# A change to a kernel

A Trainium2 kernel in raw Bass. Each change is traced through the code before it is run; then its result is given, and at the end why.

## The inputs

From the reference program:

~~~python
kernel_name = 'mk_xattn_ffn_d4_seqx_r8_5ffce7'
~~~

The reference program's inputs, by name, type and shape:

~~~text
x: float32 [8, 256, 128]
ctx_1024: float32 [8, 256, 128]
mask_Bx1xSxS2_ik1: int32 [8, 1, 256, 256]
mask_Bx1x1xS2_if1: int32 [8, 1, 1, 256]
mask_1x1xSxS2_fk1: float32 [1, 1, 256, 256]
L0_xattn_igate_kernel: float32 [384, 4]
L0_xattn_igate_bias: float32 [4]
L0_xattn_fgate_kernel: float32 [384, 4]
L0_xattn_fgate_bias: float32 [4]
L0_xattn_rms_scale: float32 [32]
L0_ffn_clip_x: float32 [1]
L0_ffn_clip_down: float32 [1]
L0_ffn_w_gate: float32 [352, 128]
L0_ffn_w_up: float32 [352, 128]
L0_ffn_w_down: float32 [128, 352]
L1_xattn_W_out: float32 [128, 128]
L1_xattn_b_out: float32 [128]
L1_ffn_w_gate: float32 [384, 128]
L1_ffn_w_up: float32 [384, 128]
L1_ffn_w_down: float32 [128, 384]
L2_xattn_Wv: float32 [8, 8]
L2_xattn_Wk: float32 [8, 8]
L2_xattn_Wq: float32 [8, 8]
L2_xattn_Wo: float32 [128, 128]
L2_xattn_bo: float32 [128]
L2_ffn_Wqkv: float32 [6, 128, 3072]
L2_ffn_q_scale: float32 [6, 64]
L2_ffn_k_scale: float32 [6, 64]
L2_ffn_Wo: float32 [6, 1024, 128]
L2_ffn_ln_g: float32 [6, 128]
L2_ffn_ln_b: float32 [6, 128]
L2_ffn_W1: float32 [6, 128, 682]
L2_ffn_b1: float32 [6, 682]
L2_ffn_W2: float32 [6, 341, 128]
L2_ffn_b2: float32 [6, 128]
L3_xattn_wq: float32 [128, 128]
L3_xattn_bq: float32 [128]
L3_xattn_wk: float32 [128, 128]
L3_xattn_bk: float32 [128]
L3_xattn_wv: float32 [128, 128]
L3_xattn_bv: float32 [128]
L3_xattn_wo: float32 [128, 128]
L3_xattn_bo: float32 [128]
L3_ffn_ln1_w: float32 [128]
L3_ffn_ln1_b: float32 [128]
L3_ffn_ln2_w: float32 [128]
L3_ffn_ln2_b: float32 [128]
L3_ffn_conv_w: float32 [128, 1, 3]
L3_ffn_attn_w: float32 [128, 384]
L3_ffn_proj_w: float32 [128, 128]
L3_ffn_router_w: float32 [128, 4]
L3_ffn_expert_wv: float32 [4, 128, 1024]
L3_ffn_expert_proj: float32 [4, 512, 128]
~~~

## The kernel

This version passes the check below. Parts that the changes do not touch are left out, as marked.

~~~python
from contextlib import ExitStack
import numpy as np
import concourse.bass as bass
from concourse import mybir
ALU = mybir.AluOpType
ACT = mybir.ActivationFunctionType
F32 = mybir.dt.float32
BF16 = mybir.dt.bfloat16
I32 = mybir.dt.int32
AX = mybir.AxisListType
P = 128
B, S, E = 8, 256, 128
# ... lines 13 to 17 left out
class Steps:
    def __init__(self, eng, sem, base=0):
        self.eng, self.sem, self.base, self.n = eng, sem, base, 0
    def then(self, ins):
        self.n += 1
        ins.then_inc(self.sem, 1)
        self.eng.wait_ge(self.sem, self.base + self.n)
# ... lines 25 to 28 left out
def run_stage(nc, names, body):
    with ExitStack() as ctx:
        handles = [ctx.enter_context(nc.semaphore(f"{n}_{nc.next_id()}")) for n in names]
        body(*handles)
        nums = sorted(h.num for h in handles)
        first = nums[0]
        for n, after in zip(nums, nums[1:] + [None]):
            if after != n + 1:
                nc.gpsimd.sem_clear(range(first, n + 1))
                first = after
        nc.all_engine_barrier()
# ... lines 40 to 66 left out
def layer_norm(nc, C, HT, gain=None, shift=None, src=None):
    src = C.XT if src is None else src
# ... lines 69 to 160 left out
def mlstm_gates(nc, C, G):
    def body(loaded, projected, u_split, exp_ready, own, w_ready, softplus_ready, lf_ready, lf_turned, cs_ready, cs_turned, M_ready, M_turned, m_ready, floor_ready):
        with ExitStack() as s:
# ... lines 164 to 179 left out
            GV = bankG[:, 0:NT * 2 * L0_NH].rearrange("p (t g) -> p t g", t=NT)
# ... lines 181 to 274 left out
def mlstm_heads(nc, C, G):
    NH, HD = L0_NH, L0_HD
# ... lines 277 to 281 left out
            sel = sb("sel", [NH, NH, P])
# ... lines 283 to 286 left out
            VA = sb("VA", [P, 2, NH, HD + 1])
# ... lines 288 to 303 left out
                    def values(h):
                        pe.wait_ge(c_ready, b * NH + (h + 1))
                        nc.tensor.matmul(bankO[:, h * 33:(h + 1) * 33], cT[:, h, 0:P], VA[:, 0, h, :], start=True, stop=True, skip_group_check=True)
                        nc.tensor.matmul(bankO[:, (4 + h) * 33:(5 + h) * 33], cT[:, h, P:2 * P], VA[:, 0, h, :], start=True, stop=False, skip_group_check=True)
                        return nc.tensor.matmul(bankO[:, (4 + h) * 33:(5 + h) * 33], cT[:, h, 2 * P:3 * P], VA[:, 1, h, :], start=False, stop=True, skip_group_check=True)
# ... lines 309 to 386 left out
    G = Core()
    with ExitStack() as s:
        sb = sbuf(nc, s)
        G.query_exponent = sb("query_exponent", [L0_NH, TOK])
        G.em_col, G.key_factor, G.query_factor, G.key_exponent = (sb(n, [P, NT * L0_NH]) for n in ("em_col", "key_factor", "query_factor", "key_exponent"))
# ... lines 392 to 529 left out
            mx, am, mt, rem = sb("mx", [P, 1]), sb("am", [P, 1]), sb("mt", [P, 3]), sb("rem", [P, 1])
# ... lines 531 to 570 left out
        sb = sbuf(nc, s)
# ... lines 572 to 578 left out
NH, HD = 16, 8
NG = NH // 2
STACK = [(0, 3, 0, 0), (3, 2, 1, 0), (5, 1, 2, 0)]
ROWS = 6 * HD
def split_parts(nc, C, A, QT, KT):
    def body(hi, rest1, mid, rest2, lo, stored):
        with ExitStack() as s:
            sb = sbuf(nc, s)
            parts = sb("parts", [P, 2, 3, TOK], BF16)
# ... lines 588 to 590 left out
            def _(act):
                for n, src in enumerate((QT, KT)):
                    nc.scalar.activation(parts[:, n, 0, :], src[:, :], ACT.Copy).then_inc(hi, 1)
                for n in range(2):
                    act.wait_ge(rest1, n + 1)
                    nc.scalar.activation(parts[:, n, 1, :], rest[:, n, :], ACT.Copy).then_inc(mid, 1)
                for n in range(2):
                    act.wait_ge(rest2, n + 1)
                    nc.scalar.activation(parts[:, n, 2, :], rest[:, n, :], ACT.Copy).then_inc(lo, 1)
            @block.vector
            def _(dve):
                for n, src in enumerate((QT, KT)):
                    dve.wait_ge(hi, n + 1)
                    nc.vector.tensor_tensor(rest[:, n, :], src[:, :], parts[:, n, 0, :], ALU.subtract).then_inc(rest1, 1)
                for n in range(2):
                    dve.wait_ge(mid, n + 1)
                    nc.vector.tensor_tensor(rest[:, n, :], rest[:, n, :], parts[:, n, 1, :], ALU.subtract).then_inc(rest2, 1)
            @block.sync
            def _(sp):
                for k, done in enumerate((hi, mid, lo)):
                    for n in range(2):
                        sp.wait_ge(done, n + 1)
                        sp.dma_start(C.qk_parts[n, k, :, :], parts[:, n, k, :]).then_inc(stored, 16)
                sp.wait_ge(stored, 96)
# ... lines 615 to 814 stand in the diff
            sb = sbuf(nc, s)
            mi = sb("mi", [P, B, 2, S], I32)
            wo_rows = sb("wo_rows", [P, E])
            block = s.enter_context(nc.Block())
            @block.sync
            def _(sp):
                sp.dma_start(mi[:, :, :, :], C.i["mask_Bx1xSxS2_ik1"].rearrange("b o (t p) k -> p (b o) t k", p=P)).then_inc(loaded, 16)
                sp.dma_start(wo_rows[:, :], C.i["L1_xattn_W_out"]).then_inc(loaded, 16)
                sp.dma_start(A.bo_t[:, :], C.i["L1_xattn_b_out"].unsqueeze(1)).then_inc(loaded, 16)
# ... lines 824 to 847 left out
def l1_xattn(nc, C):
    layer_norm(nc, C, C.HT)
    split_parts(nc, C, None, C.HT, C.CT)
    A = Core()
    with ExitStack() as s:
        sb = sbuf(nc, s)
        A.MQ, A.MK = sb("MQ", [P, B, 2, S], BF16), sb("MK", [P, B, 2, S], BF16)
        A.wo_t, A.bo_t = sb("wo_t", [P, E]), sb("bo_t", [P, 1])
        VA = sb("VA", [P, NT, NH * (HD + 1)])
        A.VA, A.VA4 = VA, VA[:, :, :].rearrange("p n (h e) -> p n h e", h=NH)
        l1_prepare(nc, C, A)
        A.wo, A.bo = A.wo_t[:, :], A.bo_t[:, :]
        A.scale = float(E) ** -0.5
        A.key_mask = None
        MQf, MKf = A.MQ[:, :, :, :].rearrange("p b t s -> p (b t s)"), A.MK[:, :, :, :].rearrange("p b t s -> p (b t s)")
        A.masks = [(lambda b: MQf[:, bass.ds(b * (2 * S), 2 * S)], lambda b: MKf[:, bass.ds(b * (2 * S), 2 * S)])]
# ... lines 864 to 896 left out
def l2_prepare(nc, C, A):
    def body(loaded, spread, rep_ready, rep_kept, mask_made, stored, own):
        with ExitStack() as s:
# ... lines 900 to 920 left out
            def _(dve):
                dve.wait_ge(loaded, 16 * 7)
                nc.vector.tensor_scalar(mb[:, :], mi[:, :], 0, -1e20, ALU.is_equal, ALU.mult).then_inc(mask_made, 1)
                for n in range(3):
                    last = nc.vector.tensor_copy(w8r[:, n, :, :], w8[:, n, :].unsqueeze(1).to_broadcast([HD, NH, HD]))
# ... lines 926 to 933 left out
            def _(pe):
# ... lines 935 to 937 left out
                nc.tensor.transpose(C.ps[0][:, P:2 * P], wo_rows[:, :], C.ident[:, :]).then_inc(rep_ready, 1)
    run_stage(nc, ["loaded", "spread", "rep_ready", "rep_kept", "mask_made", "stored", "own"], body)
def l2_xattn(nc, C):
    layer_norm(nc, C, C.HT)
    A = Core()
    with ExitStack() as s:
        sb = sbuf(nc, s)
        A.bd = sb("bd", [P, 3, P])
        A.wo_t, A.bo_t = sb("wo_t", [P, E]), sb("bo_t", [P, 1])
        VA = sb("VA", [P, NT, NH * (HD + 1)])
        A.VA, A.VA4 = VA, VA[:, :, :].rearrange("p n (h e) -> p n h e", h=NH)
        l2_prepare(nc, C, A)
        A.w = {"q": A.bd[:, 0, :], "k": A.bd[:, 1, :], "v": A.bd[:, 2, :]}
        A.qk_bias = {"q": (0.0, 1.0), "k": (0.0, 1.0)}
        A.v_bias = None
        with ExitStack() as s2:
            A.QT, A.KT = sbuf(nc, s2)("QT", [P, TOK]), sbuf(nc, s2)("KT", [P, TOK])
            project_qkv(nc, C, A, None)
# ... lines 956 to 962 stand in the diff
    def body(loaded, made, turned, own):
        with ExitStack() as s:
            sb = sbuf(nc, s)
            mf, r = sb("mf", [P, 2, S]), sb("mr", [P, 2, S])
            block = s.enter_context(nc.Block())
            @block.sync
            def _(sp):
# ... lines 970 to 972 left out
                for n, name in enumerate("qko"):
                    sp.dma_start(A.bt[:, n:n + 1], C.i[f"L3_xattn_b{name}"].unsqueeze(1)).then_inc(loaded, 16)
                sp.dma_start(A.v_bias[:, :], C.i["L3_xattn_bv"].unsqueeze(0).to_broadcast([P, E])).then_inc(loaded, 16)
# ... lines 976 to 997 left out
def l3_xattn(nc, C):
    layer_norm(nc, C, C.HT)
    A = Core()
    with ExitStack() as s:
        sb = sbuf(nc, s)
        A.wt, A.bt, A.v_bias = sb("w_qkvo", [P, 4, E]), sb("b_qko", [P, 3]), sb("v_bias", [P, E])
        A.MQ, A.MK = sb("MQ3", [P, 3, 2, S], BF16), sb("MK3", [P, 3, 2, S], BF16)
        VA = sb("VA", [P, NT, NH * (HD + 1)])
        A.VA, A.VA4 = VA, VA[:, :, :].rearrange("p n (h e) -> p n h e", h=NH)
        l3x_prepare(nc, C, A)
        A.w = {"q": A.wt[:, 0, :], "k": A.wt[:, 1, :], "v": A.wt[:, 2, :]}
        A.qk_bias = {"q": (A.bt[:, 0:1], float(HD) ** -0.5), "k": (A.bt[:, 1:2], 1.0)}
# ... lines 1010 to 1013 left out
        A.wo, A.bo = A.wt[:, 3, :], A.bt[:, 2:3]
        A.scale = 1.0
        A.key_mask = None
        A.masks = [(lambda b, k=k: A.MQ[:, k, :, :].rearrange("p t s -> p (t s)"), lambda b, k=k: A.MK[:, k, :, :].rearrange("p t s -> p (t s)")) for k in range(3)]
# ... lines 1018 to 1059 left out
def l1_ffn_body(nc, C, F):
    N3 = 3 * TOK
    def body(xmax, spread, x_ready, gu_ready, gu_kept, sig_in, sig_out, o_int, y_ready, added, own):
        with ExitStack() as s:
            sb = sbuf(nc, s)
            U, G, SG = sb("U", [P, 3, TOK]), sb("G", [P, 3, TOK]), sb("SG", [P, 3, TOK])
# ... lines 1066 to 1166 left out
KW = WIN + P
# ... lines 1168 to 1170 left out
def local_attention(nc, C, L, layer):
    def body(loaded, tables, xs_ready, f_full, f_free, t1_ready, swapped, t2_ready, n2_summed, n2_ready, root_ready, rot_ready, s_ready, e_ready, x_ready, t_ready, pt_kept, o_ready,
             o_kept, w_full, w_free, v_moved, own_b, own_f, own_a, own_t):
        with ExitStack() as s:
# ... lines 1175 to 1179 left out
            TB = sb("TB", [P, 2, 2, LD])
# ... lines 1181 to 1217 left out
            def _(pe):
# ... lines 1219 to 1265 left out
                def values(u, c, first):
                    J, p = u
                    pe.wait_ge(pt_kept, J * 4 + (c + 1))
                    if not (first and c == 0):
                        pe.wait_ge(o_kept, J * 4 + c)
                    for k in range(4):
                        h = 4 * c + k
                        out = bankO[:, k * (LD + 1):(k + 1) * (LD + 1)]
                        mm = nc.tensor.matmul(out, pO[:, c % 2, k, :], VV[:, p, h, :], start=True, stop=(p == 0), skip_group_check=True)
                        if p == 1:
                            mm = nc.tensor.matmul(out, pP[:, c % 2, k, :], VP[:, h, :], start=False, stop=True, skip_group_check=True)
                    mm.then_inc(o_ready, 1)
# ... lines 1278 to 1285 left out
                def project(J):
                    pe.wait_ge(w_free, J * 3 + 2)
                    for g in range(8):
                        mm = nc.tensor.matmul(bankW[:, 0:P], Wo[:, g, :], oT[:, g, :], start=(g == 0), stop=(g == 7))
                    mm.then_inc(w_full, 1)
                def steps(bk, fr, batches, moved, first=False, before=True):
# ... lines 1292 to 1310 left out
                    values(bk, 1, False)
                    scores(bk, 3, moved)
                    turn_p(bk, 2)
                    turn_o(bk, 0, not before)
# ... lines 1315 to 1325 stand in the diff
                with pe.Fori(1, B - 1) as b:
                    steps((b * 2, 0), (b * 2 + 1, 1), b + 1, None)
                    steps((b * 2 + 1, 1), (b * 2 + 2, 0), b + 2, b + 1)
                steps((2 * B - 2, 0), (2 * B - 1, 1), B, None)
                steps((2 * B - 1, 1), None, None, B)
                project(2 * B - 1)
            @block.vector
            def _(dve):
# ... lines 1334 to 1336 left out
                nc.vector.memset(lnb[:, :], 0.5 * SH * float(np.log(2.0))).then_inc(own_t, 1)
                dve.wait_ge(loaded, 16 * 12)
                for p in range(2):
                    nc.vector.tensor_tensor(TA[:, p, :, :], base[:, 0, p, :, :], scl[:, :, :], ALU.mult)
                    last = nc.vector.tensor_tensor(TB[:, p, :, :], base[:, 1, p, :, :], scw[:, :, :], ALU.mult)
                last.then_inc(tables, 1)
                def shift(b, first):
# ... lines 1344 to 1346 left out
                    nc.vector.tensor_copy(xs[64:P, 1:S], C.XT[64:P, bass.ds(b * S, S - 1)]).then_inc(xs_ready, 1)
                def front_a(u, half):
                    J, p = u
                    H = slice(HH * half, HH * half + HH)
                    dve.wait_ge(f_free, J * FRONT_ROUNDS + (2 * half + 2))
                    nc.vector.tensor_reduce(n2[:, half, :, :], sq[:, :, H, :], AX.X, ALU.add).then_inc(n2_summed, 1)
                    nc.vector.tensor_tensor(t1[:, :, H, :], qk[:, :, H, :], TA[:, p, :, :].unsqueeze(2).to_broadcast([P, 2, HH, LD]), ALU.mult).then_inc(t1_ready, 1)
                    dve.wait_ge(n2_summed, J * 2 + (half + 1))
                    nc.vector.tensor_scalar(n2[:, half, :, :], n2[:, half, :, :], 1e-24, None, ALU.max).then_inc(n2_ready, 1)
                def front_scale(u, half, st):
                    J, p = u
                    H = slice(HH * half, HH * half + HH)
                    x = rt[:, half, :, :]
                    dve.wait_ge(root_ready, J * 2 + (half + 1))
                    dve.wait_ge(n2_ready, J * 2 + (half + 1))
                    st.then(nc.vector.tensor_tensor(x, n2[:, half, :, :], ry2[:, half, :, :], ALU.mult))
                    st.then(nc.vector.tensor_scalar(x, x, -0.5, 1.5, ALU.mult, ALU.add))
                    st.then(nc.vector.tensor_tensor(x, x, ry[:, half, :, :], ALU.mult))
                    dve.wait_ge(t2_ready, J * 2 + (half + 1))
                    nc.vector.tensor_tensor(t1[:, :, H, :], t1[:, :, H, :], x.unsqueeze(3).to_broadcast([P, 2, HH, LD]), ALU.mult).then_inc(rot_ready, 1)
                def centre(u, c, st):
# ... lines 1368 to 1373 left out
                    for hh in range(2):
                        last = nc.vector.tensor_tensor(e[:, c % 2, hh, :, :], v[:, hh, :, :], mx[:, c % 2, hh, :].unsqueeze(2).to_broadcast([P, 2, KW]), ALU.subtract)
                    last.then_inc(e_ready, 1)
                def normalise(u, c, st):
                    J, p = u
                    dve.wait_ge(o_ready, J * 4 + (c + 1))
                    v = bankO[:, 0:4 * (LD + 1)].rearrange("p (k d) -> p k d", k=4)
                    st.then(nc.vector.reciprocal(rec[:, :], v[:, :, LD]))
                    nc.vector.tensor_tensor(ob[:, 4 * c:4 * c + 4, :], v[:, :, 0:LD], rec[:, :].unsqueeze(2).to_broadcast([P, 4, LD]), ALU.mult).then_inc(o_kept, 1)
                def residual(J):
                    dve.wait_ge(w_full, J * 3 + 3)
                    x = C.XT[:, bass.ds(J * P, P)] if not isinstance(J, int) else C.XT[:, J * P:(J + 1) * P]
                    nc.vector.tensor_tensor(x, x, bankW[:, 0:P], ALU.add).then_inc(w_free, 1)
                def steps(bk, fr, batch=None, first=False, prev=True):
# ... lines 1388 to 1400 left out
                    if fr is not None:
                        front_a(fr, 0)
                    if prev:
                        residual(bk[0] - 1)
                    normalise(bk, 0, sb_)
# ... lines 1406 to 1415 stand in the diff
                        front_scale(fr, 1, st)
                    assert sb_.n == 8
                dve.wait_ge(tables, 1)
                steps(None, (0, 0), 0, True)
# ... lines 1420 to 1446 left out
            def _(act):
                nc.scalar.preload_act_table_set(LN_EXP)
                act.wait_ge(own_t, 1)
                def keep_front(u, r, first):
# ... lines 1451 to 1468 left out
                    else:
                        kind, half = r % 2, (r - 6) // 2
                        G = slice(4 * half, 4 * half + 4)
# ... lines 1472 to 1480 left out
                def weights(u, c):
                    J, p = u
                    act.wait_ge(e_ready, J * 4 + (c + 1))
                    v = e[:, c % 2, :, :, :].rearrange("p a x k -> p (a x k)")
                    nc.scalar.activation(v, v, ACT.Exp, scale=8.0).then_inc(x_ready, 1)
# ... lines 1486 to 1497 left out
                def steps(bk, fr, first=False):
# ... lines 1499 to 1515 left out
                    if fr is not None:
                        root(fr, 0)
                    f(2)
                    weights(bk, 2)
                    f(3)
                    keep_p(bk, 2)
                    keep_o(bk, 0)
# ... lines 1523 to 1534 stand in the diff
                    steps((b * 2 + 1, 1), (b * 2 + 2, 0))
                steps((2 * B - 2, 0), (2 * B - 1, 1))
                steps((2 * B - 1, 1), None)
    run_stage(nc, ["loaded", "tables", "xs_ready", "f_full", "f_free", "t1_ready", "swapped", "t2_ready", "n2_summed", "n2_ready", "root_ready", "rot_ready", "s_ready", "e_ready", "x_ready", "t_ready",
                   "pt_kept", "o_ready", "o_kept", "w_full", "w_free", "v_moved", "own_b", "own_f", "own_a", "own_t"], body)
def geglu_prepare(nc, C, L, layer):
    def body(loaded):
        with nc.Block() as block:
            @block.sync
            def _(sp):
                one = lambda name: C.i[f"L2_ffn_{name}"][bass.ds(layer, 1)]
                sp.dma_start(L.W1[:, :], one("W1").rearrange("o p n -> p (o n)")).then_inc(loaded, 16)
                for t, (i0, n) in enumerate(FIT):
                    sp.dma_start(L.W2[0:n, t, :], one("W2")[:, i0:i0 + n, :].rearrange("o p n -> p (o n)")).then_inc(loaded, 16)
                    for a in range(2):
                        sp.dma_start(L.b1[0:n, a, t:t + 1], one("b1")[:, a * FI + i0:a * FI + i0 + n].rearrange("o p -> p o")).then_inc(loaded, 16)
                for k, name in enumerate(("b2", "ln_g", "ln_b")):
                    sp.dma_start(L.cols[:, k:k + 1], one(name).rearrange("o p -> p o")).then_inc(loaded, 16)
                sp.wait_ge(loaded, 16 * 13)
            @block.vector
            def _(dve):
                v = lambda t: t[64:P, :].rearrange("p (b s) -> p b s", b=B)
                nc.vector.memset(v(L.XS)[:, :, 0:1], 0.0)
                nc.vector.tensor_copy(L.XS[0:64, :], C.XT[0:64, :])
                nc.vector.tensor_copy(v(L.XS)[:, :, 1:S], v(C.XT)[:, :, 0:S - 1])
# ... lines 1560 to 1607 left out
        sb = sbuf(nc, s)
# ... lines 1609 to 1613 left out
        layer_norm(nc, C, C.XT, src=L.X0)
# ... lines 1615 to 1620 left out
def keep_input(nc, C, X0, columns=()):
    def body(kept, loaded):
        with nc.Block() as block:
            @block.sync
            def _(sp):
                for dst, src in columns:
                    sp.dma_start(dst, src.unsqueeze(1)).then_inc(loaded, 16)
                if columns:
                    sp.wait_ge(loaded, 16 * len(columns))
            @block.vector
            def _(dve):
                nc.vector.tensor_copy(X0[:, :], C.XT[:, :]).then_inc(kept, 1)
    run_stage(nc, ["kept", "loaded"], body)
def add_input(nc, C, X0):
    def body(added):
        with nc.Block() as block:
            @block.vector
            def _(dve):
                nc.vector.tensor_tensor(C.XT[:, :], C.XT[:, :], X0[:, :], ALU.add).then_inc(added, 1)
    run_stage(nc, ["added"], body)
def rotary_tables():
    half = np.arange(0, LD, 2, dtype=np.float32)
# ... lines 1643 to 1836 left out
def l3_ffn(nc, C):
    with ExitStack() as s0:
# ... lines 1839 to 1841 left out
        layer_norm(nc, C, C.XT, src=X0)
        layer_norm(nc, C, C.HT, gain=cols[:, 0:1], shift=cols[:, 1:2])
        A = Core()
        with ExitStack() as s:
# ... lines 1846 to 1849 left out
            VA = sb("VA", [P, NT, NH * (HD + 1)])
# ... lines 1851 to 1860 left out
        layer_norm(nc, C, C.HT, gain=cols[:, 2:3], shift=cols[:, 3:4])
# ... lines 1862 to 1873 left out
def causal_masks():
    hidden = np.where(np.arange(S)[None, :] > np.arange(S)[:, None], NEG, 0.0)
    rows = lambda m: np.ascontiguousarray(m.reshape(2, P, S).transpose(1, 0, 2))
    return rows(hidden), rows(hidden.T)
def program(nc, ins, consts, out, stages):
    C = Core()
    C.i, C.c, C.out = ins, consts, out
    with ExitStack() as ctx:
        def sb(name, shape, dt=F32):
            return ctx.enter_context(nc.sbuf_tensor(name, shape, dt))
        C.psum = ctx.enter_context(nc.psum_tensor("psum", [P, 8, 512], F32))
        C.ps = [C.psum[:, n, :] for n in range(8)]
        C.ident = sb("ident", [P, P])
        C.identb = sb("identb", [P, P], BF16)
        C.mean_w = sb("mean_w", [P, P])
        C.eps = sb("eps", [P, 1])
        C.one = sb("one", [P, 1])
        C.XT = sb("XT", [P, TOK])
        C.CT = sb("CT", [P, TOK])
        C.CN = sb("CN", [P, NT, E])
        C.HT = sb("HT", [P, TOK])
        C.qk_parts = nc.dram_tensor("qk_parts", (2, 3, P, TOK), BF16, kind="Internal").ap()
        C.key_bias = nc.dram_tensor("key_bias", (B, S), BF16, kind="Internal").ap()
        load_inputs(nc, C)
        for stage in stages:
# ... lines 1899 to 1904 stand in the diff
    key, query = np.arange(P)[:, None], np.arange(P)[None, :]
    return {
        "ident": ident, "identb": ident.astype(bf16),
# ... lines 1908 to 1913 stand in the diff
    }
def build(nc, inputs, stages):
    arrays, ins, consts = {}, {}, {}
    for group, values in ((ins, inputs), (consts, constants())):
        for name, a in values.items():
            a = np.ascontiguousarray(a)
# ... lines 1920 to 1928 left out
    arrays, _ = build(nc, {name: np.asarray(a) for name, a in inputs.items()}, range(len(STAGES)))
    r = run_bass_kernel_spmd(nc, [arrays], core_ids=[0])
    return np.asarray(r.results[0]["out_0_dram"])
~~~

## The check

Each version is built for the chip and then run in the instruction-level simulator with its race detector on. The run must end, and the outputs must be finite and agree with the reference within bounds. A version can fail by a data race, a semaphore race, a deadlock, NaN or inf, wrong values, a read of memory that it has not written, or a refusal by the build. The simulator fills memory that was never written with NaN and refuses most reads of bytes that still belong to an earlier tile.

## Change 1, to the kernel above

~~~diff
--- before.py
+++ after.py
@@ -615,200 +615,245 @@
     run_stage(nc, ["hi", "rest1", "mid", "rest2", "lo", "stored"], body)
 def attend(nc, C, A):
     KR = ROWS + (1 if A.key_mask is not None else 0)
-    LOADS = 24 + (2 if A.key_mask is not None else 0)
-    def body(stacked0, stacked1, sel_in, ones_set, v_staged, a_ready, a_max, nm_ready, nm_turned, nm_kept, b_ready, p_ready, pv_done,
-             o_normed, o_turned, oT_kept, y_ready, added, own):
-        stacked = (stacked0, stacked1)
+    LOADS = 4 * sum(n for _, n, _, _ in STACK) + (2 if A.key_mask is not None else 0)
+    VW = 32
+    HG = NG // 2
+    def body(stacked00, stacked01, stacked10, stacked11, consts_in, ones_set, v_staged, a_ready, a_max, nm_ready, nm_turned, nm_kept, b_ready, p_ready, pv_done,
+             o_kept, o_placed, o_normed, y_ready, added, own):
+        stacked = ((stacked00, stacked01), (stacked10, stacked11))
         with ExitStack() as s:
             sb = sbuf(nc, s)
             QS, KS = sb("QS", [P, 2, NG, S], BF16), sb("KS", [P, 2, NG, S], BF16)
             sel = sb("selm", [P, NH, P], BF16)
-            VB = sb("VB", [P, 2, 2, NH, HD + 1])
+            place = sb("place", [P, 4, 2, P])
+            VB = sb("VB", [P, 2, 2, NH, VW])
             mx = sb("mx", [P, 2, NH])
             nm = sb("nm", [P, 2, 2, 4, NH], BF16)
             nr = sb("nr", [P, 2, NH])
             NMT = sb("NMT", [P, 2, S], BF16)
             PT = sb("PT", [P, 2, 2, 2, S])
-            rec = sb("rec", [P, 2, NH])
-            o = sb("oatt", [P, 2, NH, HD])
+            OH = sb("o_heads", [P, 2, 2, S])
+            rec = sb("rec", [P, S])
             oT = sb("oT", [P, S])
             block = s.enter_context(nc.Block())
             bankA = C.ps[0:2]
-            bankB = (C.ps[2:4], C.ps[4:6])
+            bankB = (C.psum[:, 2:4, :], C.psum[:, 4:6, :])
             bankO, bankT = C.ps[6], C.ps[7]
             NMP = bankA[0][:, 0:S // 2].bitcast(BF16)
-            O = bankO[:, 0:288].rearrange("p (t h e) -> p t h e", t=2, h=NH)
             @block.sync
             def _(sp):
                 for r in (0, 64):
-                    sp.dma_start(sel[r:r + 48, :, :], C.c["max_rows"]).then_inc(sel_in, 16)
+                    sp.dma_start(sel[r:r + 48, :, :], C.c["max_rows"]).then_inc(consts_in, 16)
+                sp.dma_start(place[:, :, :, :], C.c["head_places"]).then_inc(consts_in, 16)
                 sp.wait_ge(ones_set, 2)
-                def load(t, p):
+                def load(t, p, half):
+                    done = stacked[p][half]
+                    G = slice(half * HG, half * HG + HG)
                     for s0, n, qp, kp in STACK:
                         for hh in range(2):
-                            src = C.qk_parts[0, qp, :, bass.ds(t * S, S)].rearrange("(g x d) t -> x d g t", x=2, d=HD)[hh]
+                            rows = slice(64 * hh + HD * s0, 64 * hh + HD * (s0 + n))
+                            parts = lambda w: C.qk_parts[w, :, :, bass.ds(t * S, S)].rearrange("k (g x d) t -> x k d g t", x=2, d=HD)[hh][:, :, G, :]
                             for k in range(n):
-                                r = 64 * hh + HD * (s0 + k)
-                                sp.dma_start(QS[r:r + HD, p, :, :], src).then_inc(stacked[p], 16)
-                                srck = C.qk_parts[1, kp + k, :, bass.ds(t * S, S)].rearrange("(g x d) t -> x d g t", x=2, d=HD)[hh]
-                                sp.dma_start(KS[r:r + HD, p, :, :], srck).then_inc(stacked[p], 16)
+                                sp.dma_start(QS[rows.start + HD * k:rows.start + HD * (k + 1), p, G, :], parts(0)[qp]).then_inc(done, 16)
+                                sp.dma_start(KS[rows.start + HD * k:rows.start + HD * (k + 1), p, G, :], parts(1)[kp + k]).then_inc(done, 16)
                     if A.key_mask is not None:
                         for hh in range(2):
-                            sp.dma_start(KS[64 * hh + ROWS:64 * hh + ROWS + 1, p, :, :], A.key_mask(t)).then_inc(stacked[p], 16)
+                            sp.dma_start(KS[64 * hh + ROWS:64 * hh + ROWS + 1, p, G, :], A.key_mask(t)).then_inc(done, 16)
                 for p in range(2):
-                    load(p, p)
+                    for half in range(2):
+                        load(p, p, half)
                 with sp.Fori(0, B // 2 - 1) as i:
                     for p in range(2):
-                        sp.wait_ge(b_ready, i * 16 + 8 * (p + 1))
-                        load(i * 2 + (2 + p), p)
+                        for half in range(2):
+                            sp.wait_ge(b_ready, i * 16 + (8 * p + 4 * half + 4))
+                            load(i * 2 + (2 + p), p, half)
             @block.gpsimd
             def _(pool):
+                def stage(n, p):
+                    for t in range(2):
+                        nc.gpsimd.tensor_copy(VB[:, p, t, :, 0:HD + 1], A.VA[:, bass.ds(n * 2 + t, 1), :].rearrange("p o (h e) -> p (o h) e", h=NH)).then_inc(v_staged, 1)
+                pool.wait_ge(ones_set, 2)
                 for p in range(2):
-                    nc.gpsimd.tensor_copy(VB[:, p, :, :, :].rearrange("p t h e -> p t (h e)"), A.VA[:, 2 * p:2 * p + 2, :]).then_inc(v_staged, 1)
+                    stage(p, p)
                 with pool.Fori(0, B // 2 - 1) as i:
                     for p in range(2):
                         pool.wait_ge(pv_done, i * 16 + 8 * (p + 1))
-                        nc.gpsimd.tensor_copy(VB[:, p, :, :, :].rearrange("p t h e -> p t (h e)"), A.VA[:, bass.ds(i * 4 + (4 + 2 * p), 2), :]).then_inc(v_staged, 1)
+                        stage(i * 2 + (2 + p), p)
             @block.tensor
             def _(pe):
-                pe.wait_ge(sel_in, 32)
+                pe.wait_ge(consts_in, 48)
                 NM = len(A.masks) if A.masks else 0
-                with pe.Fori(0, B // 2) as i:
-                    def pass_a(p, h):
-                        if not (p == 0 and h < 2):
-                            pe.wait_ge(a_max, i * 32 + (16 * p + h - 1))
-                        r = slice(64 * (h % 2), 64 * (h % 2) + KR)
+                def pass_a(n, p, h):
+                    if h % (2 * HG) == 0:
+                        half = h // (2 * HG)
+                        pe.wait_ge(stacked[p][half], loads_due(n, p))
+                    if not (isinstance(n, int) and n == 0 and h < 2):
+                        pe.wait_ge(a_max, n * NH + (h - 1))
+                    r = slice(64 * (h % 2), 64 * (h % 2) + KR)
+                    for t in range(2):
+                        out = bankA[h % 2][:, t * S:(t + 1) * S]
+                        mm = nc.tensor.matmul(out, QS[r, p, h // 2, t * P:(t + 1) * P], KS[r, p, h // 2, :], start=(t == 0), stop=(NM == 0), skip_group_check=True)
+                    for k in range(NM):
+                        mm = nc.tensor.matmul(bankA[h % 2][:, :], C.identb[:, :], A.masks[k][0](n), start=False, stop=(k == NM - 1), skip_group_check=True)
+                    mm.then_inc(a_ready, 1)
+                def loads_due(n, p):
+                    return (n - p) * (8 * LOADS) + 16 * LOADS
+                def pass_b(n, p, sl):
+                    if not (isinstance(n, int) and n == 0 and sl < 2):
+                        pe.wait_ge(p_ready, n * 8 + (sl - 1))
+                    for x in range(2):
+                        h = 2 * sl + x
+                        r = slice(64 * x, 64 * x + KR)
+                        bank = bankB[sl % 2][:, x, :]
                         for t in range(2):
-                            out = bankA[h % 2][:, t * S:(t + 1) * S]
-                            mm = nc.tensor.matmul(out, QS[r, p, h // 2, t * P:(t + 1) * P], KS[r, p, h // 2, :], start=(t == 0), stop=(NM == 0), skip_group_check=True)
+                            nc.tensor.matmul(bank[:, t * S:(t + 1) * S], KS[r, p, sl, t * P:(t + 1) * P], QS[r, p, sl, :], start=(t == 0), stop=False, skip_group_check=True)
                         for k in range(NM):
-                            mm = nc.tensor.matmul(bankA[h % 2][:, :], C.identb[:, :], A.masks[k][0](i * 2 + p), start=False, stop=(k == NM - 1), skip_group_check=True)
-                        mm.then_inc(a_ready, 1)
-                    def pass_b(p, sl):
-                        if sl >= 2:
-                            pe.wait_ge(p_ready, i * 16 + (8 * p + sl - 1))
+                            nc.tensor.matmul(bank, C.identb[:, :], A.masks[k][1](n), start=False, stop=False, skip_group_check=True)
+                        for t in range(2):
+                            mm = nc.tensor.matmul(bank[:, t * S:(t + 1) * S], sel[64 * x:64 * x + 48, h, :], NMT[64 * x:64 * x + 48, p, :], start=False, stop=True, skip_group_check=True)
+                    mm.then_inc(b_ready, 1)
+                def values(n, p, sl):
+                    pe.wait_ge(p_ready, n * 8 + (sl + 1))
+                    if sl == 0:
+                        pe.wait_ge(v_staged, n * 2 + 2)
+                    if sl % 4 == 0 and not (isinstance(n, int) and n == 0 and sl == 0):
+                        pe.wait_ge(o_kept, n * 2 + sl // 4)
+                    for kt in range(2):
                         for x in range(2):
                             h = 2 * sl + x
-                            r = slice(64 * x, 64 * x + KR)
-                            bank = bankB[sl % 2][x]
-                            for t in range(2):
-                                out = bank[:, t * S:(t + 1) * S]
-                                nc.tensor.matmul(out, KS[r, p, sl, t * P:(t + 1) * P], QS[r, p, sl, :], start=(t == 0), stop=False, skip_group_check=True)
-                            for k in range(NM):
-                                nc.tensor.matmul(bank[:, :], C.identb[:, :], A.masks[k][1](i * 2 + p), start=False, stop=False, skip_group_check=True)
-                            for t in range(2):
-                                mm = nc.tensor.matmul(bank[:, t * S:(t + 1) * S], sel[64 * x:64 * x + 48, h, :], NMT[64 * x:64 * x + 48, p, :], start=False, stop=True, skip_group_check=True)
-                        mm.then_inc(b_ready, 1)
-                    def values(p, sl):
-                        pe.wait_ge(p_ready, i * 16 + (8 * p + sl + 1))
-                        for x in range(2):
-                            h = 2 * sl + x
-                            for t in range(2):
-                                for kt in range(2):
-                                    mm = nc.tensor.matmul(bankO[:, t * 144 + h * 9:t * 144 + h * 9 + 9], PT[:, sl % 2, x, kt, t * P:(t + 1) * P], VB[:, p, kt, h, :], start=(kt == 0), stop=(kt == 1), skip_group_check=True)
-                        mm.then_inc(pv_done, 1)
-                    def turn_max(p):
-                        pe.wait_ge(nm_ready, i * 2 + (p + 1))
-                        for t in range(2):
-                            mm = nc.tensor.transpose(NMP[:, t * P:(t + 1) * P], nm[:, t, :, :, :].rearrange("p a k h -> p (a k h)"), C.identb[:, :])
-                        mm.then_inc(nm_turned, 1)
-                        pe.wait_ge(nm_kept, i * 2 + (p + 1))
-                    def turn_out(p):
-                        pe.wait_ge(o_normed, i * 2 + (p + 1))
-                        for t in range(2):
-                            mm = nc.tensor.transpose(bankT[:, t * P:(t + 1) * P], o[:, t, :, :].rearrange("p h d -> p (h d)"), C.ident[:, :])
-                        mm.then_inc(o_turned, 1)
-                    def project(p):
-                        pe.wait_ge(oT_kept, i * 2 + (p + 1))
-                        nc.tensor.matmul(bankT[:, S:2 * S], A.wo, oT[:, :], start=True, stop=True, skip_group_check=True).then_inc(y_ready, 1)
-                    pe.wait_ge(stacked[0], i * (16 * LOADS) + 16 * LOADS)
-                    for h in range(NH):
-                        pass_a(0, h)
-                    turn_max(0)
-                    pe.wait_ge(stacked[1], i * (16 * LOADS) + 16 * LOADS)
-                    pe.wait_ge(v_staged, i * 2 + 1)
+                            out = bankO[VW * (h % 4):VW * (h % 4 + 1), (h // 4 % 2) * S:(h // 4 % 2 + 1) * S]
+                            mm = nc.tensor.matmul(out, VB[:, p, kt, h, :], PT[:, sl % 2, x, kt, :], start=(kt == 0), stop=(kt == 1), skip_group_check=True)
+                    mm.then_inc(pv_done, 1)
+                def turn_max(n):
+                    pe.wait_ge(nm_ready, n + 1)
+                    for t in range(2):
+                        mm = nc.tensor.transpose(NMP[:, t * P:(t + 1) * P], nm[:, t, :, :, :].rearrange("p a k h -> p (a k h)"), C.identb[:, :])
+                    mm.then_inc(nm_turned, 1)
+                def place_out(n):
+                    pe.wait_ge(o_kept, n * 2 + 2)
+                    if not (isinstance(n, int) and n == 0):
+                        pe.wait_ge(added, n)
+                    for k in range(2):
+                        for g in range(4):
+                            mm = nc.tensor.matmul(bankT[:, k * S:(k + 1) * S], place[:, g, k, :], OH[:, g // 2, g % 2, :], start=(g == 0), stop=(g == 3), skip_group_check=True)
+                    mm.then_inc(o_placed, 1)
+                def project(n):
+                    pe.wait_ge(o_normed, n + 1)
+                    nc.tensor.matmul(bankT[:, 0:S], A.wo, oT[:, :], start=True, stop=True, skip_group_check=True).then_inc(y_ready, 1)
+                def batch(n, p, after, before):
+                    pe.wait_ge(nm_kept, n + 1)
                     for sl in range(8):
-                        pass_a(1, 2 * sl)
-                        pass_b(0, sl)
-                        pass_a(1, 2 * sl + 1)
+                        pass_b(n, p, sl)
+                        if after is not None:
+                            pass_a(after, 1 - p, 2 * sl)
+                            pass_a(after, 1 - p, 2 * sl + 1)
+                        if sl == 1 and before:
+                            place_out(n - 1)
+                        if sl == 3 and before:
+                            project(n - 1)
                         if sl >= 1:
-                            values(0, sl - 1)
-                    values(0, 7)
-                    turn_max(1)
-                    turn_out(0)
-                    pe.wait_ge(v_staged, i * 2 + 2)
-                    for sl in range(8):
-                        pass_b(1, sl)
-                        if sl == 2:
-                            project(0)
-                        if sl >= 1:
-                            values(1, sl - 1)
-                    values(1, 7)
-                    turn_out(1)
-                    project(1)
+                            values(n, p, sl - 1)
+                    values(n, p, 7)
+                    if after is not None:
+                        turn_max(after)
+                for h in range(NH):
+                    pass_a(0, 0, h)
+                turn_max(0)
+                batch(0, 0, 1, False)
+                batch(1, 1, 2, True)
+                with pe.Fori(1, B // 2 - 1) as i:
+                    batch(i * 2, 0, i * 2 + 1, True)
+                    batch(i * 2 + 1, 1, i * 2 + 2, True)
+                batch(B - 2, 0, B - 1, True)
+                batch(B - 1, 1, None, True)
+                place_out(B - 1)
+                project(B - 1)
             @block.vector
             def _(dve):
                 nc.vector.memset(QS[32:64, :, :, :], 1.0)
                 nc.vector.memset(QS[96:128, :, :, :], 1.0).then_inc(ones_set, 1)
+                nc.vector.memset(VB[:, :, :, :, :], 0.0)
                 nc.vector.memset(KS[32:64, :, :, :], 1.0)
                 nc.vector.memset(KS[96:128, :, :, :], 1.0).then_inc(ones_set, 1)
                 nc.vector.memset(nm[:, :, :, :, :], 0.0)
-                with dve.Fori(0, B // 2) as i:
-                    st = Steps(dve, own, i * 12)
-                    def maxima(p):
-                        for h in range(NH):
-                            dve.wait_ge(a_ready, i * 32 + (16 * p + h + 1))
-                            nc.vector.tensor_reduce(mx[:, :, h], bankA[h % 2][:, :].rearrange("p (t k) -> p t k", t=2), AX.X, ALU.max).then_inc(a_max, 1)
-                        dve.wait_ge(a_max, i * 32 + 16 * (p + 1))
-                        st.then(nc.vector.tensor_scalar(nm[:, :, 0, 0, :], mx[:, :, :], -1.0, None, ALU.mult))
-                        st.then(nc.vector.scalar_tensor_tensor(nr[:, :, :], mx[:, :, :], -1.0, nm[:, :, 0, 0, :], ALU.mult, ALU.subtract))
-                        st.then(nc.vector.tensor_copy(nm[:, :, 0, 1, :], nr[:, :, :]))
-                        st.then(nc.vector.tensor_tensor(nr[:, :, :], nr[:, :, :], nm[:, :, 0, 1, :], ALU.subtract))
-                        st.then(nc.vector.tensor_copy(nm[:, :, 0, 2, :], nr[:, :, :]))
-                        nc.vector.tensor_copy(nm[:, :, 1, 0:3, :], nm[:, :, 0, 0:3, :]).then_inc(nm_ready, 1)
-                    def normalise(p):
-                        dve.wait_ge(pv_done, i * 16 + 8 * (p + 1))
-                        st.then(nc.vector.reciprocal(rec[:, :, :], O[:, :, :, HD]))
-                        nc.vector.tensor_tensor(o[:, :, :, :].rearrange("p t h d -> p (t h) d"), O[:, :, :, 0:HD].rearrange("p t h d -> p (t h) d"),
-                                                rec[:, :, :].rearrange("p t h -> p (t h)").unsqueeze(2).to_broadcast([P, 2 * NH, HD]), ALU.mult).then_inc(o_normed, 1)
-                    def residual(p):
-                        dve.wait_ge(y_ready, i * 2 + (p + 1))
-                        x = C.XT[:, bass.ds(i * (2 * S) + p * S, S)]
-                        nc.vector.scalar_tensor_tensor(x, bankT[:, S:2 * S], A.bo, x, ALU.add, ALU.add).then_inc(added, 1)
-                    maxima(0)
-                    maxima(1)
-                    normalise(0)
-                    residual(0)
-                    normalise(1)
-                    residual(1)
-                    assert st.n == 12, st.n
+                def maximum(n, h):
+                    dve.wait_ge(a_ready, n * NH + (h + 1))
+                    nc.vector.tensor_reduce(mx[:, :, h], bankA[h % 2][:, :].rearrange("p (t k) -> p t k", t=2), AX.X, ALU.max).then_inc(a_max, 1)
+                def split_max(n):
+                    dve.wait_ge(a_max, n * NH + NH)
+                    st = Steps(dve, own, n * 6)
+                    st.then(nc.vector.tensor_scalar(nm[:, :, 0, 0, :], mx[:, :, :], -1.0, None, ALU.mult))
+                    st.then(nc.vector.scalar_tensor_tensor(nr[:, :, :], mx[:, :, :], -1.0, nm[:, :, 0, 0, :], ALU.mult, ALU.subtract))
+                    st.then(nc.vector.tensor_copy(nm[:, :, 0, 1, :], nr[:, :, :]))
+                    st.then(nc.vector.tensor_tensor(nr[:, :, :], nr[:, :, :], nm[:, :, 0, 1, :], ALU.subtract))
+                    st.then(nc.vector.tensor_copy(nm[:, :, 0, 2, :], nr[:, :, :]))
+                    nc.vector.tensor_copy(nm[:, :, 1, 0:3, :], nm[:, :, 0, 0:3, :]).then_inc(nm_ready, 1)
+                def normalise(n):
+                    dve.wait_ge(o_placed, n + 1)
+                    nc.vector.reciprocal(rec[:, :], bankT[:, S:2 * S]).then_inc(own, 1)
+                    dve.wait_ge(own, n * 6 + 12)
+                    nc.vector.tensor_tensor(oT[:, :], bankT[:, 0:S], rec[:, :], ALU.mult).then_inc(o_normed, 1)
+                def residual(n):
+                    dve.wait_ge(y_ready, n + 1)
+                    x = C.XT[:, bass.ds(n * S, S)]
+                    nc.vector.scalar_tensor_tensor(x, bankT[:, 0:S], A.bo, x, ALU.add, ALU.add).then_inc(added, 1)
+                def batch(n, after, before):
+                    for sl in range(8):
+                        if after is not None:
+                            maximum(after, 2 * sl)
+                            maximum(after, 2 * sl + 1)
+                        if sl == 2 and before:
+                            normalise(n - 1)
+                        if sl == 4 and before:
+                            residual(n - 1)
+                    if after is not None:
+                        split_max(after)
+                for h in range(NH):
+                    maximum(0, h)
+                split_max(0)
+                batch(0, 1, False)
+                batch(1, 2, True)
+                with dve.Fori(1, B // 2 - 1) as i:
+                    batch(i * 2, i * 2 + 1, True)
+                    batch(i * 2 + 1, i * 2 + 2, True)
+                batch(B - 2, B - 1, True)
+                batch(B - 1, None, True)
+                normalise(B - 1)
+                residual(B - 1)
             @block.scalar
             def _(act):
                 nc.scalar.preload_act_table_set(LN_EXP)
-                with act.Fori(0, B // 2) as i:
-                    def keep_max(p):
-                        act.wait_ge(nm_turned, i * 2 + (p + 1))
-                        nc.scalar.activation(NMT[:, p, :], NMP, ACT.Copy).then_inc(nm_kept, 1)
-                    def weights(p, sl):
-                        act.wait_ge(b_ready, i * 16 + (8 * p + sl + 1))
-                        if sl >= 2:
-                            act.wait_ge(pv_done, i * 16 + (8 * p + sl - 1))
-                        for x in range(2):
-                            last = nc.scalar.activation(PT[:, sl % 2, x, :, :].rearrange("p t s -> p (t s)"), bankB[sl % 2][x][:, :], ACT.Exp, scale=A.scale)
-                        last.then_inc(p_ready, 1)
-                    def keep_out(p):
-                        act.wait_ge(o_turned, i * 2 + (p + 1))
-                        nc.scalar.activation(oT[:, :], bankT[:, 0:S], ACT.Copy).then_inc(oT_kept, 1)
-                    keep_max(0)
+                def keep_max(n, p):
+                    act.wait_ge(nm_turned, n + 1)
+                    nc.scalar.activation(NMT[:, p, :], NMP, ACT.Copy).then_inc(nm_kept, 1)
+                def weights(n, sl):
+                    act.wait_ge(b_ready, n * 8 + (sl + 1))
+                    if not (isinstance(n, int) and n == 0 and sl < 2):
+                        act.wait_ge(pv_done, n * 8 + (sl - 1))
+                    nc.scalar.activation(PT[:, sl % 2, :, :, :].rearrange("p x t s -> p x (t s)"), bankB[sl % 2], ACT.Exp, scale=A.scale).then_inc(p_ready, 1)
+                def keep_out(n, half):
+                    act.wait_ge(pv_done, n * 8 + (4 * half + 4))
+                    if half == 0 and not (isinstance(n, int) and n == 0):
+                        act.wait_ge(o_placed, n)
+                    nc.scalar.activation(OH[:, half, :, :].rearrange("p g s -> p (g s)"), bankO[:, :], ACT.Copy).then_inc(o_kept, 1)
+                def batch(n, p, after):
                     for sl in range(8):
-                        weights(0, sl)
-                    keep_max(1)
-                    keep_out(0)
-                    for sl in range(8):
-                        weights(1, sl)
-                    keep_out(1)
-    run_stage(nc, ["stacked0", "stacked1", "sel_in", "ones_set", "v_staged", "a_ready", "a_max", "nm_ready", "nm_turned", "nm_kept", "b_ready", "p_ready", "pv_done",
-                   "o_normed", "o_turned", "oT_kept", "y_ready", "added", "own"], body)
+                        weights(n, sl)
+                        if sl == 4:
+                            keep_out(n, 0)
+                    keep_out(n, 1)
+                    if after is not None:
+                        keep_max(after, 1 - p)
+                keep_max(0, 0)
+                batch(0, 0, 1)
+                batch(1, 1, 2)
+                with act.Fori(1, B // 2 - 1) as i:
+                    batch(i * 2, 0, i * 2 + 1)
+                    batch(i * 2 + 1, 1, i * 2 + 2)
+                batch(B - 2, 0, B - 1)
+                batch(B - 1, 1, None)
+    run_stage(nc, ["stacked00", "stacked01", "stacked10", "stacked11", "consts_in", "ones_set", "v_staged", "a_ready", "a_max", "nm_ready", "nm_turned", "nm_kept", "b_ready", "p_ready",
+                   "pv_done", "o_kept", "o_placed", "o_normed", "y_ready", "added", "own"], body)
 def l1_prepare(nc, C, A):
     def body(loaded, made, turned, kept, wo_turned):
         with ExitStack() as s:
@@ -956,7 +1001,7 @@
             split_parts(nc, C, A, A.QT, A.KT)
         A.wo, A.bo = A.wo_t[:, :], A.bo_t[:, :]
         A.scale = float(E) ** -0.5
-        A.key_mask = lambda t: C.key_bias[bass.ds(t, 1), :].unsqueeze(1).to_broadcast([1, NG, S])
+        A.key_mask = lambda t: C.key_bias[bass.ds(t, 1), :].unsqueeze(1).to_broadcast([1, NG // 2, S])
         A.masks = None
         attend(nc, C, A)
 def l3x_prepare(nc, C, A):
@@ -1315,11 +1360,11 @@
                     f(4)
                     f(5)
                     values(bk, 2, False)
+                    f(6)
                     turn_p(bk, 3)
+                    f(7)
                     values(bk, 3, False)
-                    f(6)
                     turn_o(bk, 1, False)
-                    f(7)
                 steps(None, (0, 0), 1, None, first=True)
                 steps((0, 0), (1, 1), 1, None, before=False)
                 steps((1, 1), (2, 0), 2, 1)
@@ -1406,10 +1451,10 @@
                     centre(bk, 2, sb_)
                     normalise(bk, 1, sb_)
                     if fr is not None:
-                        front_a(fr, 1)
+                        front_scale(fr, 0, st)
                     centre(bk, 3, sb_)
                     if fr is not None:
-                        front_scale(fr, 0, st)
+                        front_a(fr, 1)
                     normalise(bk, 2, sb_)
                     normalise(bk, 3, sb_)
                     if fr is not None:
@@ -1523,12 +1568,12 @@
                     f(4)
                     weights(bk, 3)
                     f(5)
+                    f(6)
                     keep_p(bk, 3)
+                    f(7)
                     if fr is not None:
                         root(fr, 1)
-                    f(6)
                     keep_o(bk, 1)
-                    f(7)
                 steps(None, (0, 0), True)
                 with act.Fori(0, B - 1) as b:
                     steps((b * 2, 0), (b * 2 + 1, 1))
@@ -1899,6 +1944,13 @@
             stage(nc, C)
         store_output(nc, C, C.XT)
 STAGES = [l0_xattn, l0_ffn, l1_xattn, l1_ffn, l2_xattn, l2_ffn, l3_xattn, l3_ffn]
+def head_places():
+    out = np.zeros((P, 4, 2, P), np.float32)
+    for h in range(NH):
+        row, feature = 32 * (h % 4), HD * h
+        out[row:row + HD, h // 4, 0, feature:feature + HD] = np.eye(HD)
+        out[row + HD, h // 4, 1, feature:feature + HD] = 1.0
+    return out
 def constants():
     ident = np.eye(P, dtype=np.float32)
     bf16 = mybir.dt.np(BF16)
@@ -1908,6 +1960,7 @@
         "causal_kq": np.where(key > query, NEG, 0.0).astype(bf16),
         "rotary": rotary_tables(), "window": window_mask().astype(bf16),
         "rope8": rope_rows(), "causal_q": causal_masks()[0].astype(bf16), "causal_k": causal_masks()[1].astype(bf16),
+        "head_places": head_places(),
         "head_blocks": np.kron(np.eye(NH), np.ones((HD, HD))).astype(np.float32),
         "max_rows": np.ascontiguousarray(np.repeat(np.tile(np.eye(NH), (3, 1))[:, :, None], P, 2).astype(bf16)),
         "head_rows": np.ascontiguousarray(np.repeat(np.eye(L0_NH, dtype=np.float32)[:, :, None], P, 2)),
~~~

### Trace

1. The diff in order.
- `attend` header: `LOADS`, `VW = 32`, `HG = 4`, four `stacked` semaphores, `consts_in`, `o_kept`, `o_placed`; new tiles `place`, `OH`; wider `VB`; `rec` becomes [P, S].
- sync: loads split into halves of four groups; `head_places` is loaded.
- gpsimd: `stage(n, p)` copies V into 9 of 32 columns, two `v_staged` counts per batch.
- tensor: software pipeline over batches; `values` writes bankO in 32-partition strips; `place_out` and `project` use bankT.
- vector: `maximum`, `split_max`, `normalise`, `residual`, with `own` counted as `n * 6`.
- scalar: one Exp per slot over two banks, plus `keep_out` into `OH`.
- `l2_xattn`: the key mask is broadcast over NG // 2.
- `local_attention`: f(6) and f(7) move on PE and ACT; `front_scale(fr, 0)` is swapped with `front_a(fr, 1)` on DVE.
- Constants: `head_places`.

2. Loads. Does the count match? STACK has n = 3 + 2 + 1 = 6. With two `hh` and two DMAs each, that is 24 per half, equal to `4 * 6`, and the key mask adds 2. `loads_due(n, p)` gives 16·LOADS for n = p, 32·LOADS for n = p + 2, and 64·LOADS for n = 6 + p. A reload of p, half waits for `b_ready` at `i*16 + 8p + 4*half + 4`, so slots 0..3 (or 4..7) of the old batch have been read by pass_b, and pass_a of that batch came earlier on the PE. The Trainium skill, on TensorE, states that matmuls complete in program order. The previous fill of that semaphore was also waited in full before those reads. The loads close.

3. V staging. `VB` is zeroed on DVE before the KS memset that raises `ones_set` to 2, and the pool waits for 2. `stage(0, 0)` gives 2 counts and `stage(1, 1)` gives 4; the PE waits `n * 2 + 2`, that is 2, 4, and 16 for n = 7. Restaging waits `pv_done` at 8(n + 1). Columns 9..31 stay zero, so the full 32-column stationary operand is written.

4. values. Does interleaving two open groups in bankO lose sums? With kt outside and x inside, the two heads have different h % 4, hence different quadrants. The Trainium skill's PSUM page makes the zero region the bank times the quadrants written, so the second start does not clear the first. Heads 0..7 fill both halves, and sl = 4 waits `o_kept >= 2n + 1`, which `keep_out(n, 0)` raises after `pv_done >= 8n + 4`. `values(3)` is issued in PE slot 4, before `values(4)` waits, so no cycle is formed.

5. place_out and project. `OH[:, g // 2, g % 2]` holds heads 4g..4g+3 at rows 32*(h % 4), and `head_places` uses those rows and features 8h. Row +8 carries the denominator to eight features. All 128 output rows get positive denominators. bankT is rewritten by project only after `o_normed`, and by the next place only after `added`. `OH` is overwritten only after `o_placed >= n`. The data flow holds.

6. bankA and scores. `pass_a` of the next batch follows `wait_ge(nm_kept, n + 1)`, so NMP in bank 0 has been read. The h = 0 wait for n = 1 is `a_max >= 15` and h = 1 waits 16. `pass_b` at n = 1, sl = 0 waits `p_ready >= 7`, which frees slot 0, last used by sl = 6. PT waits `pv_done >= 7` likewise.

7. The DVE count `own`. Who increments it? Only the five `st.then` calls of `split_max` (tensor_scalar, scalar_tensor_tensor, tensor_copy, tensor_tensor, tensor_copy) and the reciprocal of `normalise`. The sixth line of `split_max` raises `nm_ready`. The memsets raise `ones_set` or nothing. The old `assert st.n == 12` agrees: two times five, plus two reciprocals.

8. First trip. `split_max(0)` has base 0 and waits for 1, 2, 3, 4, 5, leaving `own` = 5. Then comes `batch(0, 1, False)`: `before` is False, so neither `normalise` nor `residual` runs. Maxima 0..15 of batch 1 run, and then `split_max(1)` builds `Steps(dve, own, 6)`. Its first `then` sets self.n to 1, raises `own` from 5 to 6 by `then_inc(self.sem, 1)`, and issues `wait_ge(own, 6 + 1)`, a wait for 7.

9. Could another increment bring `own` to 7? The next one on the DVE stands behind this wait. The pool, PE, ACT and sync bodies of `attend` name `own` nowhere. The first reciprocal is in `batch(1, 2, True)`, after `split_max(1)`. The count before `split_max(n)` is 5n + (n - 1) = 6n - 1 for n ≥ 1, one short of the base used. For n = 2 it would be 11 against base 12.

10. Does `normalise` agree with that finding? `normalise(0)` waits `0 * 6 + 12`; at that place the increments are 5 + 5 + 1 = 11. It is one short as well. So the numbers treat each batch as having six counts from the outset, while the pipeline has no reciprocal in batch 0. DVE stops at value 6, `nm_ready` stays at 1, `turn_max(1)` on PE waits for 2, ACT waits `nm_turned >= 2`, and everything stalls.

11. Remaining places. Mask: the destination is [1, 4, 256] and the broadcast is now [1, 4, 256], which match. SBUF growth is about 4 KiB (`place`) + 5.75 (`VB`) + 4 (`OH`), with small changes in `rec` and `o`; in `l1_xattn` the visible tiles stay far below the limit. Reading two banks in one activation is covered by the Trainium skill's note that TRN2 can read several PSUM banks with one instruction. In `local_attention`, PE and ACT keep f(6), f(7) in the same relative order; the helper `f` is left out, so its waits are not decided here. By its `layer` stages it comes at the FFN, and in any case it cannot lift the stall in `attend`.

12. Weighing. The `own` shortfall is certain on every schedule and is met in the first `attend`, in `l1_xattn`, at the end of batch 0. No printed access before it is unordered. A refusal by the build over strip outputs or access patterns is possible but unsupported. The forecast is a run that stops with DVE waiting for 7 at value 6.

Verdict before the run: it deadlocks (chance of passing: 3 in 100).

### Result

The version deadlocked.

~~~text
DeadlockException: Deadlock detected!
simulate(): machine quiescent with 22 timeline(s) still parked — deadlock:
  core 0 I-18751: parked on SemWait { wait: SyncWait { sync_type: semaphore, id: 194, ant_name: Some("b_ready_2038"), wait_mode: sem_ge_reg, wait_value: None, wait_reg: Some("SP_tmp_2324") }, receive_overhead_ns: 0 }
  core 0 I-18778: parked on SemWait { wait: SyncWait { sync_type: semaphore, id: 196, ant_name: Some("pv_done_2040"), wait_mode: sem_ge_reg, wait_value: None, wait_reg: Some("Pool_tmp_2517") }, receive_overhead_ns: 8 }
  core 0 I-2808: parked on SemWait { wait: SyncWait { sync_type: semaphore, id: 191, ant_name: Some("nm_ready_2035"), wait_mode: sem_ge_imm, wait_value: Some(2), wait_reg: None }, receive_overhead_ns: 29 }
  core 0 I-4069: parked on SemWait { wait: SyncWait { sync_type: semaphore, id: 202, ant_name: Some("own_2046"), wait_mode: sem_ge_imm, wait_value: Some(7), wait_reg: None }, receive_overhead_ns: 7 }
[cut]
~~~

## Trying a fix

Steps 9 and 10 found it: `own_2046`, parked on 7, is `split_max(1)`; `nm_ready_2035`, parked on 2, is `turn_max(1)`. The message is cut. `normalise(B - 1)` awaits 54 but reaches 48, so a uniform shift fails. Separate counts for splits and reciprocals cure both.

~~~diff
--- before.py
+++ after.py
@@ -620,5 +620,5 @@
     HG = NG // 2
     def body(stacked00, stacked01, stacked10, stacked11, consts_in, ones_set, v_staged, a_ready, a_max, nm_ready, nm_turned, nm_kept, b_ready, p_ready, pv_done,
-             o_kept, o_placed, o_normed, y_ready, added, own):
+             o_kept, o_placed, o_normed, y_ready, added, own, rec_ready):
         stacked = ((stacked00, stacked01), (stacked10, stacked11))
         with ExitStack() as s:
@@ -782,5 +782,5 @@
                 def split_max(n):
                     dve.wait_ge(a_max, n * NH + NH)
-                    st = Steps(dve, own, n * 6)
+                    st = Steps(dve, own, n * 5)
                     st.then(nc.vector.tensor_scalar(nm[:, :, 0, 0, :], mx[:, :, :], -1.0, None, ALU.mult))
                     st.then(nc.vector.scalar_tensor_tensor(nr[:, :, :], mx[:, :, :], -1.0, nm[:, :, 0, 0, :], ALU.mult, ALU.subtract))
@@ -791,6 +791,6 @@
                 def normalise(n):
                     dve.wait_ge(o_placed, n + 1)
-                    nc.vector.reciprocal(rec[:, :], bankT[:, S:2 * S]).then_inc(own, 1)
-                    dve.wait_ge(own, n * 6 + 12)
+                    nc.vector.reciprocal(rec[:, :], bankT[:, S:2 * S]).then_inc(rec_ready, 1)
+                    dve.wait_ge(rec_ready, n + 1)
                     nc.vector.tensor_tensor(oT[:, :], bankT[:, 0:S], rec[:, :], ALU.mult).then_inc(o_normed, 1)
                 def residual(n):
@@ -854,5 +854,5 @@
                 batch(B - 1, 1, None)
     run_stage(nc, ["stacked00", "stacked01", "stacked10", "stacked11", "consts_in", "ones_set", "v_staged", "a_ready", "a_max", "nm_ready", "nm_turned", "nm_kept", "b_ready", "p_ready",
-                   "pv_done", "o_kept", "o_placed", "o_normed", "y_ready", "added", "own"], body)
+                   "pv_done", "o_kept", "o_placed", "o_normed", "y_ready", "added", "own", "rec_ready"], body)
 def l1_prepare(nc, C, A):
     def body(loaded, made, turned, kept, wo_turned):
~~~

`split_max(n)` now starts at exactly 5n, and `normalise(n)` awaits its own n + 1, in the prologue, the loop and the tail alike. The stage takes one more semaphore, 22 in all, fewer than the 26 of `local_attention`. The printed waits of `attend` close without a cycle. What remains is the reordered `local_attention`, whose helper `f` is left out, and wrong values that the stall hid. Chance of passing: 86 in 100.

The patched version passed the check.

The run confirms the separate counts, from prologue to tail: the patch cures the fault, adds no order beyond the waits `own` was meant to give, and gives up no overlap or part of the change, only one more semaphore. The pass also covers the reordered `local_attention`, though no run tested that hunk alone. The patched version was not run on a chip. The printed code shows no further place to mend.

## Why change 1 failed

The rule comes from the code: a wait beyond every reachable increment never passes, and an increment that stands behind the wait on the same engine cannot help it. A chip would hang too (not run); the Trainium skill's page on debugging hangs names unsatisfiable semaphore waits as a cause.

Before the change the base was `i * 12`, and every trip made 5 + 5 + 1 + 1 counts before the next base, guarded by `assert st.n == 12`.

The trace in hindsight. The trace's forecast was right, and for the real cause; steps 7 to 9 decided it. Step 10's 11 against 12 recounts correctly, and the shortfall stays at one up to n = 6. At the tail no further `split_max` runs, so `normalise(B - 1)` falls six short, which the trace did not count.

Step 12's "first `attend`, in `l1_xattn`" rests on left-out lines, as does step 11's placing of `local_attention` at the FFN. The part of the message that is shown names neither stage.

The patched version keeps the strip outputs in bankO, the two-bank activation, the `OH` and bankT hand-offs and the `local_attention` reordering, so the doubts about a refusal or a race there are settled for the check. The simulator pass settles nothing about them on a chip.

To carry over. When a loop with a per-trip semaphore base is turned into a software pipeline, recount every increment of that semaphore before each base and each wait, above all in the prologue and the tail, where a stage that used to contribute a count is skipped.
